# Routing stage: one-hot chunk building interleaved with the first layernorm on VectorE and GpSimd

A Trainium2 kernel in raw Bass, reviewed for correctness before it was run.

## The reference

~~~python
import numpy as np
import jax
import jax.numpy as jnp
def _softmax(x, axis=-1):
    return jax.nn.softmax(x, axis=axis)
def _gelu(x):
    return jax.nn.gelu(x, approximate=True)
def _silu(x):
    return jax.nn.silu(x)
def _sigmoid(x):
    return jax.nn.sigmoid(x)
def _layernorm(x, axis=-1, eps=1e-05):
    m = jnp.mean(x, axis=axis, keepdims=True)
    v = jnp.var(x, axis=axis, keepdims=True)
    return (x - m) / jnp.sqrt(v + eps)
def _scatter_add(tgt, idx, src, axis=0):
    return tgt.at[idx].add(src)
def _segment_sum(src, seg, n):
    return jax.ops.segment_sum(src, seg, n)
kernel_name = 'mk_macaron_d1_jaxref_r4_fd6251'
def setup_inputs(seed: int=0):
    np.random.seed(seed)
    _w = jnp.asarray
    def _L0_attn_setup():
        import jax, jax.numpy as jnp
        import numpy as np
        D_MODEL = 512
        N_HEADS = 16
        SEQ_LEN = 512
        BATCH = 2
        BIAS_MAX = 8.0
        def alibi_bias(n_heads, seq_len, dtype):
            pos = jnp.arange(1 - seq_len, 1, dtype=dtype)
            m = jnp.arange(1, n_heads + 1, dtype=dtype) * (BIAS_MAX / n_heads)
            slopes = 1.0 / 2.0 ** m
            return pos[None, :] * slopes[:, None]
        key = jax.random.key(seed)
        k1, k2, k3 = jax.random.split(key, 3)
        s = 1.0 / np.sqrt(D_MODEL)
        x = jax.random.normal(k1, (BATCH, SEQ_LEN, D_MODEL), dtype=jnp.float32)
        Wqkv = jax.random.normal(k2, (3 * D_MODEL, D_MODEL), dtype=jnp.float32) * s
        b_qkv = jnp.zeros((3 * D_MODEL,), dtype=jnp.float32)
        Wout = jax.random.normal(k3, (D_MODEL, D_MODEL), dtype=jnp.float32) * s
        b_out = jnp.zeros((D_MODEL,), dtype=jnp.float32)
        return {'x': x, 'Wqkv': Wqkv, 'b_qkv': b_qkv, 'Wout': Wout, 'b_out': b_out}
    _L0_attn_in = _L0_attn_setup()
    def _L0_ffn_setup():
        import jax, jax.numpy as jnp
        import numpy as np
        B, S, H, I, E, K = (4, 1024, 512, 256, 32, 4)
        key = jax.random.key(seed)
        k1, k2, k3, k4, k5, k6 = jax.random.split(key, 6)
        hidden_states = jax.random.normal(k1, (B, S, H), dtype=jnp.float32)
        topk_idx = jax.random.randint(k2, (B * S, K), 0, E)
        w = jax.random.uniform(k3, (B * S, K), dtype=jnp.float32)
        topk_weight = w / jnp.sum(w, axis=-1, keepdims=True)
        scale = 0.02
        gate_weight = jax.random.normal(k4, (E, I, H), dtype=jnp.float32) * scale
        up_weight = jax.random.normal(k5, (E, I, H), dtype=jnp.float32) * scale
        down_weight = jax.random.normal(k6, (E, H, I), dtype=jnp.float32) * scale
        return {'hidden_states': hidden_states, 'gate_weight': gate_weight, 'up_weight': up_weight, 'down_weight': down_weight, 'topk_idx': topk_idx, 'topk_weight': topk_weight}
    _L0_ffn_in = _L0_ffn_setup()
    _d = {'L0_attn_x': _L0_attn_in['x'], 'L0_attn_Wqkv': _L0_attn_in['Wqkv'], 'L0_attn_b_qkv': _L0_attn_in['b_qkv'], 'L0_attn_Wout': _L0_attn_in['Wout'], 'L0_attn_b_out': _L0_attn_in['b_out'], 'L0_ffn_gate_weight': _L0_ffn_in['gate_weight'], 'L0_ffn_up_weight': _L0_ffn_in['up_weight'], 'L0_ffn_down_weight': _L0_ffn_in['down_weight'], 'L0_ffn_topk_idx': _L0_ffn_in['topk_idx'], 'L0_ffn_topk_weight': _L0_ffn_in['topk_weight']}
    _x0 = _d['L0_attn_x']
    _d['L0_attn_x'] = jax.random.normal(jax.random.fold_in(jax.random.key(seed), 1), (8, 512, 512), dtype=_x0.dtype)
    del _x0
    return _d
def reference(L0_attn_x, L0_attn_Wqkv, L0_attn_b_qkv, L0_attn_Wout, L0_attn_b_out, L0_ffn_gate_weight, L0_ffn_up_weight, L0_ffn_down_weight, L0_ffn_topk_idx, L0_ffn_topk_weight):
    def _L0_attn_ref(x, Wqkv, b_qkv, Wout, b_out):
        import jax, jax.numpy as jnp
        import numpy as np
        D_MODEL = 512
        N_HEADS = 16
        SEQ_LEN = 512
        BATCH = 2
        BIAS_MAX = 8.0
        def alibi_bias(n_heads, seq_len, dtype):
            pos = jnp.arange(1 - seq_len, 1, dtype=dtype)
            m = jnp.arange(1, n_heads + 1, dtype=dtype) * (BIAS_MAX / n_heads)
            slopes = 1.0 / 2.0 ** m
            return pos[None, :] * slopes[:, None]
        B, S, D = x.shape
        H = N_HEADS
        hd = D // H
        scale = 1.0 / jnp.sqrt(jnp.asarray(hd, dtype=x.dtype))
        qkv = x @ Wqkv.T + b_qkv
        q, k, v = jnp.split(qkv, 3, axis=-1)
        q = q.reshape(B, S, H, hd)
        k = k.reshape(B, S, H, hd)
        v = v.reshape(B, S, H, hd)
        scores = jnp.einsum('bqhd,bkhd->bhqk', q, k) * scale
        bias = alibi_bias(H, S, x.dtype)
        scores = scores + bias[None, :, None, :]
        causal = jnp.tril(jnp.ones((S, S), dtype=bool))
        scores = jnp.where(causal[None, None, :, :], scores, jnp.asarray(-1000000000.0, dtype=x.dtype))
        p = jax.nn.softmax(scores, axis=-1)
        ctx = jnp.einsum('bhqk,bkhd->bqhd', p, v).reshape(B, S, D)
        return ctx @ Wout.T + b_out
    def _L0_ffn_ref(hidden_states, gate_weight, up_weight, down_weight, topk_idx, topk_weight):
        import jax, jax.numpy as jnp
        import numpy as np
        B, S, H, I, E, K = (4, 1024, 512, 256, 32, 4)
        b, s, h = hidden_states.shape
        n_experts = gate_weight.shape[0]
        top_k = topk_idx.shape[-1]
        x = hidden_states.reshape(-1, h)
        n = x.shape[0]
        flat_expert = topk_idx.reshape(-1)
        flat_weight = topk_weight.reshape(-1)
        perm = jnp.argsort(flat_expert)
        tok_sorted = jnp.repeat(jnp.arange(n), top_k)[perm]
        group_sizes = jnp.bincount(flat_expert, length=n_experts).astype(jnp.int32)
        xs = x[tok_sorted]
        g = jax.lax.ragged_dot(xs, jnp.swapaxes(gate_weight, 1, 2), group_sizes)
        u = jax.lax.ragged_dot(xs, jnp.swapaxes(up_weight, 1, 2), group_sizes)
        hmid = jax.nn.silu(g) * u
        o = jax.lax.ragged_dot(hmid, jnp.swapaxes(down_weight, 1, 2), group_sizes)
        o = o * flat_weight[perm][:, None]
        y = jnp.zeros((n, h), dtype=x.dtype).at[tok_sorted].add(o)
        return y.reshape(b, s, h)
    x = L0_attn_x
    x = x + 0.5 * _L0_ffn_ref(_layernorm(x, axis=-1), L0_ffn_gate_weight, L0_ffn_up_weight, L0_ffn_down_weight, L0_ffn_topk_idx, L0_ffn_topk_weight)
    x = x + _L0_attn_ref(_layernorm(x, axis=-1), L0_attn_Wqkv, L0_attn_b_qkv, L0_attn_Wout, L0_attn_b_out)
    x = x + 0.5 * _L0_ffn_ref(_layernorm(x, axis=-1), L0_ffn_gate_weight, L0_ffn_up_weight, L0_ffn_down_weight, L0_ffn_topk_idx, L0_ffn_topk_weight)
    return x
_drawn_inputs = setup_inputs
def setup_inputs(seed=0):
    import zlib
    import numpy as np
    out = dict(_drawn_inputs(seed))
    spreads = {'L0_attn_b_qkv': (0.0, 0.1), 'L0_attn_b_out': (0.0, 0.1)}
    factors = {'L0_ffn_gate_weight': 3.013,
     'L0_ffn_up_weight': 2.941,
     'L0_ffn_down_weight': 2.949,
     'L0_ffn_topk_weight': 6.257}
    for name, (base, spread) in spreads.items():
        noise = np.random.default_rng([zlib.crc32(name.encode()), seed]).standard_normal(out[name].shape)
        drawn = base * np.exp(spread * noise) if base else spread * noise
        out[name] = jnp.asarray(drawn.astype(out[name].dtype))
    for name, factor in factors.items():
        out[name] = (out[name] * factor).astype(out[name].dtype)
    return out
~~~

## The kernel before

This version passed the check below.

Parts that the change does not touch are left out, as marked.

~~~python
from contextlib import ExitStack
import concourse.bass as bass
from concourse import mybir
P = 128
ALU = mybir.AluOpType
ACT = mybir.ActivationFunctionType
AX = mybir.AxisListType
F32 = mybir.dt.float32
F32R = mybir.dt.float32r
BF16 = mybir.dt.bfloat16
I32 = mybir.dt.int32
T, D, E, K, I = 4096, 512, 32, 4, 256
B, S, H, HD = 8, 512, 16, 32
NP = T * K
J = NP // P
NB = NP // P + E
NT = T // P
DC = D // P
IC = I // P
WROW = DC * 2 * I + IC * D
GU = DC * 2 * I
NS = 4
SLOT0 = 4
EPS = 1e-5
NEG = -1e30
FAR = 1 << 20
KROWS = 3 * HD + 4
C_ID, C_MQ, C_MK, C_TRI, C_ROW, C_COL, C_ONE = 0, P, 2 * P, 3 * P, 4 * P, 4 * P + 256, 4 * P + 257
C_END = C_ONE + P
def ds(start, size):
    return bass.ds(start, size)
def raw(ap):
    return ap.bitcast(F32)
class Chain:
    def __init__(self, eng, sem, base=0, per=0, turn=0):
        self.eng, self.sem, self.at, self.n = eng, sem, base + turn * per, 0
    def step(self, instruction):
        instruction.then_inc(self.sem, 1)
        self.n += 1
        self.eng.wait_ge(self.sem, self.at + self.n)
def below(b, n):
    return isinstance(b, int) and b < n
def moments(v, spare, st, k):
    v.sem_inc(spare, 1)
    return v.bn_aggr(st[:, k, 6:8], st[:, k, 0:6])
def inverse_deviation(g, spare, done, turn, st, rstd):
    g.sem_inc(spare, 1)
    g.tensor_scalar(rstd[:, 0, :], st[:, :, 7], EPS, None, ALU.add).then_inc(done, 1)
    g.wait_ge(done, turn * 2 + 1)
    g.tensor_tensor(rstd[:, 0, :], rstd[:, 0, :], rstd[:, 1, :], ALU.pow).then_inc(done, 1)
def route(nc, tb, const_d, idx_d, x_d, xn_d):
    with ExitStack() as c:
        sb = lambda name, shape, dt=F32: c.enter_context(nc.sbuf_tensor(f"r_{name}", shape, dt))
        sem = lambda name: c.enter_context(nc.semaphore(f"r_{name}"))
        CH = 8
        NCH = J // CH
        idx, idxf = sb("idx", [P, J], I32), sb("idxf", [P, J])
        onehot, cum = sb("onehot", [P, E, J]), sb("cum", [P, E, J])
        cnt = sb("cnt", [P, E])
        small = sb("small", [P, 6, E])
        prev, ends, nblk, first, last, off = (small[:, n, :] for n in range(6))
        nblk_i = sb("nblk_i", [P, E], I32)
        pos, posi, posf = sb("pos", [P, J]), sb("posi", [P, 2, J], I32), sb("posf", [P, 2, J])
        eqp = sb("eqp", [P, 2, CH, P], BF16)
        eqc = sb("eqc", [P, 2, CH, NB], BF16)
        val = sb("val", [P, 2, CH, 2, NB], BF16)
        pair = sb("pair", [P, 2, NB])
        ended = sb("ended", [1, NB + 2, E])
        bt = sb("bt", [1, 4, NB + 2])
        xt, xo = sb("xt", [P, 4, D]), sb("xo", [P, 4, D])
        st, rstd = sb("st", [P, 4, 8]), sb("rstd", [P, 2, 4])
        ps_cnt = c.enter_context(nc.psum_tensor("r_ps_cnt", [P, 2, E], F32))
        ps_pair = c.enter_context(nc.psum_tensor("r_ps_pair", [P, 2, NB], F32))
        s_in, s_v, s_cnt, s_pre = sem("in"), sem("v"), sem("cnt"), sem("pre")
        s_pos, s_eq, s_valp, s_valc = sem("pos"), sem("eq"), sem("valp"), sem("valc")
        s_mm, s_ln, s_spare, s_spare_g = sem("mm"), sem("ln"), sem("spare"), sem("spare_g")
        s_stat, s_mom, s_rstd = sem("stat"), sem("mom"), sem("rstd")
        s_x = [sem(f"x{k}") for k in range(4)]
        s_o = [sem(f"o{k}") for k in range(4)]
        cst = tb["cst"]
        def row(n):
            return cst[:, C_ROW:C_ROW + n]
        with nc.Block() as block:
            @block.sync
            def _(sp):
                sp.dma_start(cst[:, :], const_d).then_inc(s_in, 16)
                sp.dma_start(idx[:, :], idx_d).then_inc(s_in, 16)
                for k in range(4):
                    sp.dma_start(xt[:, k, :], x_d[k * P:(k + 1) * P, :]).then_inc(s_x[k], 16)
                with sp.Fori(0, NT // 4 - 1) as i:
                    for k in range(4):
                        sp.wait_ge(s_ln, i * 4 + (k + 1))
                        sp.dma_start(xn_d[ds((i * 4 + k) * P, P), :], xo[:, k, :]).then_inc(s_o[k], 16)
                        sp.dma_start(xt[:, k, :], x_d[ds((i * 4 + 4 + k) * P, P), :]).then_inc(s_x[k], 16)
                for k in range(4):
                    t = NT - 4 + k
                    sp.wait_ge(s_ln, t + 1)
                    sp.dma_start(xn_d[t * P:(t + 1) * P, :], xo[:, k, :]).then_inc(s_o[k], 16)
                for k in range(4):
                    sp.wait_ge(s_o[k], 16 * (NT // 4))
            @block.vector
            def _(v):
                ch = Chain(v, s_v)
                ch.step(v.memset(rstd[:, 1, :], -0.5))
                v.wait_ge(s_in, 32)
                ch.step(v.tensor_copy(idxf[:, :], idx[:, :]))
                ch.step(v.tensor_tensor(onehot[:, :, :], idxf[:, :].unsqueeze(1).to_broadcast([P, E, J]),
                                        row(E).unsqueeze(2).to_broadcast([P, E, J]), ALU.is_equal))
                flat = onehot[:, :, :].rearrange("p e j -> p (e j)")
                ch.step(v.tensor_tensor_scan(cum[:, :, :].rearrange("p e j -> p (e j)"), flat, flat,
                                             0.0, ALU.add, ALU.max))
                ch.step(v.memset(small[:, 0, 0:1], 0.0))
                ch.step(v.tensor_copy(ends, cum[:, :, J - 1]))
                ch.step(v.tensor_copy(small[:, 0, 1:E], small[:, 1, 0:E - 1]))
                v.tensor_tensor(cnt[:, :], ends, prev, ALU.subtract).then_inc(s_cnt, 1)
                v.wait_ge(s_pre, 1)
                ch.step(v.tensor_scalar(nblk, ps_cnt[:, 1, :], float(P - 1), None, ALU.add))
                ch.step(v.tensor_copy(nblk_i[:, :], nblk))
                ch.step(v.tensor_scalar(nblk_i[:, :], nblk_i[:, :], 7, None, ALU.arith_shift_right))
                ch.step(v.tensor_copy(nblk, nblk_i[:, :]))
                ch.step(v.tensor_tensor_scan(last, nblk, nblk, 0.0, ALU.add, ALU.max))
                ch.step(v.tensor_tensor(first, last, nblk, ALU.subtract))
                ch.step(v.tensor_scalar(first, first, float(P), -1.0, ALU.mult, ALU.add))
                ch.step(v.tensor_tensor(first, first, prev, ALU.subtract))
                ch.step(v.tensor_tensor(off, first, ps_cnt[:, 0, :], ALU.add))
                ch.step(v.tensor_tensor(cum[:, :, :], cum[:, :, :], off.unsqueeze(2).to_broadcast([P, E, J]),
                                        ALU.add))
                ch.step(v.tensor_tensor(cum[:, :, :], cum[:, :, :], onehot[:, :, :], ALU.mult))
                ch.step(v.tensor_reduce(pos[:, :], cum[:, :, :].rearrange("p e j -> p j e"), AX.X, ALU.add))
                ch.step(v.tensor_copy(posi[:, 0, :], pos[:, :]))
                ch.step(v.tensor_scalar(posi[:, 1, :], posi[:, 0, :], 7, None, ALU.arith_shift_right))
                ch.step(v.tensor_scalar(posi[:, 0, :], posi[:, 0, :], P - 1, None, ALU.bitwise_and))
                v.tensor_copy(posf[:, :, :], posi[:, :, :]).then_inc(s_pos, 1)
                v.wait_ge(s_pos, 1)
                with v.Fori(0, NCH // 2) as i:
                    for h in range(2):
                        q = i * 2 + h
                        v.wait_ge(s_mm, q + 1)
                        v.tensor_tensor(eqp[:, h, :, :],
                                        posf[:, 0, ds(q * CH, CH)].unsqueeze(2).to_broadcast([P, CH, P]),
                                        row(P).unsqueeze(1).to_broadcast([P, CH, P]), ALU.is_equal)
                        v.tensor_tensor(eqc[:, h, :, :],
                                        posf[:, 1, ds(q * CH, CH)].unsqueeze(2).to_broadcast([P, CH, NB]),
                                        row(NB).unsqueeze(1).to_broadcast([P, CH, NB]),
                                        ALU.is_equal).then_inc(s_eq, 1)
                with v.Fori(0, NT // 4) as i:
                    for k in range(4):
                        v.wait_ge(s_x[k], i * 16 + 16)
                        mom = v.bn_stats(st[:, k, 0:6], xt[:, k, :])
                    mom.then_inc(s_stat, 1)
                    v.wait_ge(s_stat, i + 1)
                    for k in range(4):
                        mom = moments(v, s_spare, st, k)
                    mom.then_inc(s_mom, 1)
                    v.wait_ge(s_rstd, i * 2 + 2)
                    for k in range(4):
                        v.wait_ge(s_o[k], i * 16)
                        v.tensor_scalar(xo[:, k, :], xt[:, k, :], st[:, k, 6:7], rstd[:, 0, k:k + 1],
                                        ALU.subtract, ALU.mult).then_inc(s_ln, 1)
                v.wait_ge(s_mm, NCH + 2)
                ch.step(v.tensor_scalar(pair[:, 0, :], ps_pair[:, 1, :], float(J), -1.0, ALU.mult, ALU.add))
                ch.step(v.tensor_scalar(pair[:, 1, :], ps_pair[:, 0, :], 0.0, float(FAR), ALU.is_equal, ALU.mult))
                ch.step(v.tensor_tensor(pair[:, 0, :], pair[:, 0, :], ps_pair[:, 0, :], ALU.add))
                ch.step(v.tensor_tensor(pair[:, 0, :], pair[:, 0, :], pair[:, 1, :], ALU.add))
                ch.step(v.tensor_copy(tb["pair"][:, :], pair[:, 0, :]))
                ch.step(v.tensor_scalar(tb["tok"][:, :], tb["pair"][:, :], 2, None, ALU.arith_shift_right))
                ch.step(v.tensor_tensor(ended[:, :, :], last[0:1, :].unsqueeze(1).to_broadcast([1, NB + 2, E]),
                                        cst[0:1, C_ROW:C_ROW + NB + 2].unsqueeze(2).to_broadcast([1, NB + 2, E]),
                                        ALU.is_le))
                ch.step(v.tensor_reduce(bt[:, 0, :], ended[:, :, :], AX.X, ALU.add))
                ch.step(v.tensor_scalar(bt[:, 0, :], bt[:, 0, :], float(E - 1), None, ALU.min))
                ch.step(v.memset(bt[:, 1, 0:1], 1.0))
                ch.step(v.tensor_tensor(bt[:, 1, 1:NB + 2], bt[:, 0, 1:NB + 2], bt[:, 0, 0:NB + 1],
                                        ALU.not_equal))
                ch.step(v.tensor_tensor_scan(bt[:, 2, :], bt[:, 1, :], bt[:, 1, :], 2.0, ALU.add, ALU.max))
                ch.step(v.tensor_copy(tb["blk"][:, 2, :], bt[:, 2, :]))
                ch.step(v.tensor_scalar(tb["blk"][:, 2, :], tb["blk"][:, 2, :], 2, None, ALU.arith_shift_right))
                ch.step(v.tensor_copy(bt[:, 3, :], tb["blk"][:, 2, :]))
                ch.step(v.tensor_scalar(bt[:, 3, :], bt[:, 3, :], float(-NS), None, ALU.mult))
                ch.step(v.tensor_tensor(bt[:, 3, :], bt[:, 3, :], bt[:, 2, :], ALU.add))
                ch.step(v.tensor_scalar(bt[:, 3, :], bt[:, 3, :], float(WROW), float(SLOT0), ALU.mult, ALU.add))
                ch.step(v.tensor_tensor(bt[:, 1, :], bt[:, 1, :], bt[:, 3, :], ALU.mult))
                ch.step(v.tensor_copy(tb["blk"][:, 0:2, :], bt[:, 0:2, :]))
                ch.step(v.tensor_copy(tb["blk"][:, 2, :], bt[:, 3, :]))
            @block.scalar
            def _(a):
                with a.Fori(0, NCH // 2) as i:
                    for h in range(2):
                        q = i * 2 + h
                        a.wait_ge(s_eq, q + 1)
                        a.activation(val[:, h, :, 1, :], eqc[:, h, :, :], ACT.Identity,
                                     scale=cst[:, C_COL:C_COL + 1]).then_inc(s_valp, 1)
            @block.gpsimd
            def _(g):
                with g.Fori(0, NCH // 2) as i:
                    for h in range(2):
                        q = i * 2 + h
                        g.wait_ge(s_eq, q + 1)
                        g.tensor_tensor(val[:, h, :, 0, :], eqc[:, h, :, :],
                                        cst[:, ds(q * CH + (C_ROW + 1), CH)].unsqueeze(2).to_broadcast([P, CH, NB]),
                                        ALU.mult).then_inc(s_valc, 1)
                with g.Fori(0, NT // 4) as i:
                    g.wait_ge(s_mom, i + 1)
                    inverse_deviation(g, s_spare_g, s_rstd, i, st, rstd)
            @block.tensor
            def _(pe):
                pe.sem_inc(s_mm, 2)
                pe.wait_ge(s_cnt, 1)
                pe.matmul(ps_cnt[:, 0, :], cst[:, C_TRI:C_TRI + P], cnt[:, :], start=True, stop=True)
                pe.matmul(ps_cnt[:, 1, :], cst[:, C_ONE:C_ONE + P], cnt[:, :], start=True,
                          stop=True).then_inc(s_pre, 1)
                def place(q, h, first, last):
                    pe.wait_ge(s_valp, q + 1)
                    pe.wait_ge(s_valc, q + 1)
                    for j in range(CH):
                        mm = pe.matmul(ps_pair[:, :, :].rearrange("p a n -> p (a n)"), eqp[:, h, j, :],
                                       val[:, h, j, :, :].rearrange("p a n -> p (a n)"),
                                       start=(first and j == 0), stop=(last and j == CH - 1),
                                       skip_group_check=True)
                    mm.then_inc(s_mm, 1)
                place(0, 0, True, False)
                place(1, 1, False, False)
                with pe.Fori(1, NCH // 2 - 1) as i:
                    for h in range(2):
                        place(i * 2 + h, h, False, False)
                place(NCH - 2, 0, False, False)
                place(NCH - 1, 1, False, True)
def moe(nc, tb, name, w_d, xn_d, y_d):
    with ExitStack() as c:
        sb = lambda n, shape, dt=F32: c.enter_context(nc.sbuf_tensor(f"{name}_{n}", shape, dt))
        ps = lambda n: c.enter_context(nc.psum_tensor(f"{name}_{n}", [P, 2, 512], F32))
        sem = lambda n: c.enter_context(nc.semaphore(f"{name}_{n}"))
        wraw = [sb(f"wraw{r}", [P, WROW]) for r in range(NS)]
        wh, wl = sb("wh", [P, SLOT0 + NS * WROW], F32R), sb("wl", [P, SLOT0 + NS * WROW], F32R)
        it, ip = sb("it", [P, 2], I32), sb("ip", [P, 2], I32)
        xg = sb("xg", [P, 2, D])
        xh, xl = sb("xh", [P, 2, DC, P], F32R), sb("xl", [P, 2, DC, P], F32R)
        sg, hm = sb("sg", [P, 2, I]), sb("hm", [P, 2, I])
        hh, hl = sb("hh", [P, 2, IC, P], F32R), sb("hl", [P, 2, IC, P], F32R)
        ob = sb("ob", [P, 2, D])
        idle = sb("idle", [1, 2 + 2 * NS])
        psx, psg, psh, pso = ps("psx"), ps("psg"), ps("psh"), ps("pso")
        s_raw = [sem(f"raw{r}") for r in range(NS)]
        s_gat = [sem(f"gat{j}") for j in range(2)]
        s_sca = [sem(f"sca{j}") for j in range(2)]
        s_wh, s_wl = [sem("wh0"), sem("wh1")], sem("wl")
        s_zero, s_it, s_ip, s_spare = sem("zero"), sem("it"), sem("ip"), sem("spare")
        s_spare_a, s_spare_v = sem("spare_a"), sem("spare_v")
        s_xt, s_xh, s_xl = sem("xt"), sem("xh"), sem("xl")
        s_gu, s_sg, s_hm = sem("gu"), sem("sg"), sem("hm")
        s_ht, s_hh, s_hl = sem("ht"), sem("hh"), sem("hl")
        s_dn, s_ob = sem("dn"), sem("ob")
        blk = tb["blk"]
        ident = tb["cst"][:, C_ID:C_ID + P]
        rounds = lambda b, j: (b - j) * 8
        TOP = SLOT0 + (NS - 1) * WROW
        HALF = WROW // 2
        def entry(eng, which, b):
            return eng.value_load(blk[0:1, which, ds(b, 1)], min_val=0, max_val=(E - 1, TOP)[which])
        def blocks(eng, turn):
            for b in range(NS):
                turn(b, b)
            with eng.Fori(1, NB // NS - 1) as i:
                for r in range(NS):
                    turn(i * NS + r, r)
            for b in range(NB - NS, NB):
                turn(b, b % NS)
        there = lambda b: not isinstance(b, int) or b < NB
        with nc.Block() as block:
            @block.sync
            def _(sp):
                def load(b, r):
                    if not below(b, NS):
                        sp.wait_ge(s_wl, b - (NS - 1))
                    new, e = entry(sp, 1, b), entry(sp, 0, b)
                    with sp.If(new > 0):
                        sp.dma_start(wraw[r][:, :], w_d[ds(e * P, P), :]).then_inc(s_raw[r], 16)
                    with sp.Else():
                        sp.sem_inc(s_raw[r], 16)
                    sp.nop()
                blocks(sp, load)
            @block.gpsimd
            def _(g):
                def gather(b, j):
                    if not below(b, 2):
                        g.wait_ge(s_xt, b - 1)
                    g.tensor_copy(it[:, j:j + 1], tb["tok"][:, ds(b, 1)]).then_inc(s_it, 1)
                    g.wait_ge(s_it, b + 1)
                    g.sem_inc(s_spare, 1)
                    g.indirect_dma_start(xg[:, j, :], None, xn_d, bass.IndirectOffsetOnAxis(it[:, j:j + 1], 0),
                                         bounds_check=tok_max, oob_is_err=False).then_inc(s_gat[j], 16)
                def scatter(b, j):
                    g.wait_ge(s_ob, b + 1)
                    g.tensor_copy(ip[:, j:j + 1], tb["pair"][:, ds(b, 1)]).then_inc(s_ip, 1)
                    g.wait_ge(s_ip, b + 1)
                    g.sem_inc(s_spare, 1)
                    g.indirect_dma_start(y_d, bass.IndirectOffsetOnAxis(ip[:, j:j + 1], 0), ob[:, j, :], None,
                                         bounds_check=pair_max, oob_is_err=False).then_inc(s_sca[j], 16)
                tok_max, pair_max = g.alloc_register(f"{name}_tok_max"), g.alloc_register(f"{name}_pair_max")
                g.reg_mov(tok_max, T - 1)
                g.reg_mov(pair_max, NP - 1)
                g.memset(idle[:, 0:1], 0.0)
                g.memset(xg[:, :, :], 0.0).then_inc(s_zero, 1)
                g.wait_ge(s_zero, 1)
                for b in range(4):
                    gather(b, b % 2)
                with g.Fori(2, NB // 2) as i:
                    for j in range(2):
                        gather(i * 2 + j, j)
                        scatter(i * 2 + (j - 4), j)
                for b in range(NB - 4, NB):
                    scatter(b, b % 2)
                for j in range(2):
                    g.wait_ge(s_sca[j], 16 * (NB // 2))
            @block.tensor
            def _(pe):
                def turn_x(b, j):
                    pe.wait_ge(s_gat[j], rounds(b, j) + 16)
                    if not below(b, 2):
                        pe.wait_ge(s_xl, b - 1)
                    for k in range(DC):
                        mm = pe.transpose(psx[:, j, k * P:(k + 1) * P], xg[:, j, k * P:(k + 1) * P], ident)
                    mm.then_inc(s_xt, 1)
                def gate_up(b, j):
                    at = pe.snap(slot[j], min_val=0, max_val=TOP)
                    pe.wait_ge(s_wl, b + 1)
                    pe.wait_ge(s_xl, b + 1)
                    if not below(b, 2):
                        pe.wait_ge(s_hm, b - 1)
                    for k in range(DC):
                        cols = ds(at + k * 2 * I, 2 * I)
                        for n, (x, w) in enumerate(((xh, wh), (xh, wl), (xl, wh))):
                            mm = pe.matmul(psg[:, j, :], x[:, j, k, :], w[:, cols],
                                           start=(k == 0 and n == 0), stop=(k == DC - 1 and n == 2))
                    mm.then_inc(s_gu, 1)
                def down(b, j):
                    at = pe.snap(slot[j], min_val=0, max_val=TOP)
                    pe.wait_ge(s_hl, b + 1)
                    if not below(b, 2):
                        pe.wait_ge(s_ob, b - 1)
                    for k in range(IC):
                        cols = ds(at + (GU + k * D), D)
                        for n, (h, w) in enumerate(((hh, wh), (hh, wl), (hl, wh))):
                            mm = pe.matmul(pso[:, j, :], h[:, j, k, :], w[:, cols],
                                           start=(k == 0 and n == 0), stop=(k == IC - 1 and n == 2))
                    mm.then_inc(s_dn, 1)
                def turn_h(b, j):
                    pe.wait_ge(s_hm, b + 1)
                    if not below(b, 2):
                        pe.wait_ge(s_hl, b - 1)
                    for k in range(IC):
                        mm = pe.transpose(psh[:, j, k * P:(k + 1) * P], hm[:, j, k * P:(k + 1) * P], ident)
                    mm.then_inc(s_ht, 1)
                slot = [pe.alloc_register(f"{name}_slot{j}") for j in range(2)]
                def find_slot(b, j):
                    pe.reg_load(slot[j], blk[0:1, 2, ds(b, 1)])
                def turn(b, r):
                    j = r % 2
                    gate_up(b, j)
                    if there(b + 1):
                        turn_x(b + 1, 1 - j)
                    if not below(b, 1):
                        down(b - 1, 1 - j)
                    if there(b + 1):
# ... lines 365 to 368 left out
                blocks(pe, turn)
                down(NB - 1, 1)
            @block.scalar
            def _(a):
# ... lines 373 to 432 left out
                blocks(a, turn)
                result(NB - 1, 1)
            @block.vector
            def _(v):
# ... lines 437 to 487 left out
def attend(nc, tb, d):
    NG, HG, TB = H // 4, 4, S // P
    CQ = 3 * D
    STK = 16 * (2 * HG + 2)
    SCALE = float(HD) ** -0.5
    RX = 3
    A_AT = range(8, 16)
    RY, NY = 4, TB * K
# ... lines 496 to 509 left out
    FIRST = [("x", t) for t in range(TB)] + [("q", 0), ("k", 0), ("q", 1), ("k", 1), ("m", 0)]
# ... lines 511 to 536 left out
    with ExitStack() as c:
        sb = lambda n, shape, dt=F32: c.enter_context(nc.sbuf_tensor(f"a_{n}", shape, dt))
        ps = lambda n, shape: c.enter_context(nc.psum_tensor(f"a_{n}", shape, F32))
        sem = lambda n: c.enter_context(nc.semaphore(f"a_{n}"))
# ... lines 541 to 544 left out
        bqk = sb("bqk", [P, 2 * DC])
        wk = sb("wk", [P, NT * K])
        masks = sb("masks", [P, 3, P], BF16)
        stq, stk = sb("stq", [KROWS, 2 * HG, S], F32R), sb("stk", [KROWS, 2 * HG, S], F32R)
# ... lines 549 to 564 left out
        x2 = sb("x2", [P, TB, D])
        st, rstd = sb("st", [P, 2, 4, 8]), sb("rstd", [P, 2, 2, 4])
        s_spare_v, s_spare_g, s_spare_s = sem("spare_v"), sem("spare_g"), sem("spare_s")
        with ExitStack() as c1:
            bias, ones_r = xt[0:H, 0, :], qk3[0:H, 0, 0, :]
            rows, rows_l, ones = xt[32:33, 1:3, :], xth[32:33, 0:2, :], xt[32:34, 0, 0:P]
            sem1 = lambda n: c1.enter_context(nc.semaphore(f"a_{n}"))
# ... lines 572 to 575 left out
            with nc.Block() as block:
                @block.sync
                def _(sp):
# ... lines 579 to 583 left out
                    sp.wait_ge(s_c, 2)
                    for row in (0, 1):
                        for st_, at in ((stq, 3 * HD), (stk, 3 * HD + 2)):
                            sp.dma_start(raw(st_[at + row:at + row + 1, :, :]),
                                         raw(qk3[0:2 * HG, 0, 0, :])).then_inc(s_rows, 16)
                    sp.wait_ge(s_bl, 1)
# ... lines 590 to 613 left out
                def _(g):
# ... lines 615 to 625 left out
                    g.tensor_scalar(wk[:, :], wk[:, :], 0.5, None, ALU.mult)
                    g.memset(rstd[:, :, 1, :], -0.5)
        psa, psb, psw = ps("psa", [P, 2, S]), ps("psb", [P, 2, S]), ps("psw", [P, 2, S])
        psc, pss = ps("psc", [P, S]), ps("pss", [P, S])
        s_y = [sem(f"y{r}") for r in range(RY)]
        s_xin, s_acc, s_x1o = sem("xin"), sem("acc"), sem("x1o")
        s_st, s_mom, s_rd, s_xn = sem("st"), sem("mom"), sem("rd"), sem("xn")
        s_w, s_wfa, s_wfd = sem("w"), sem("wfa"), sem("wfd")
        s_xh, s_qc, s_qh, s_stk = sem("xh"), sem("qc"), sem("qh"), sem("stk")
# ... lines 635 to 642 left out
        with nc.Block() as block:
            @block.sync
            def _(sp):
# ... lines 646 to 709 left out
                stacks(1, 1)
                with sp.Fori(0, B - 1) as b:
                    batch(b)
                batch(B - 1)
            @block.gpsimd
            def _(g):
                def inverse(b, which, mom, rd):
                    g.wait_ge(mom, b + 1)
                    inverse_deviation(g, s_spare_g, rd, b, st[:, which, :, :], rstd[:, which, :, :])
                def split_context(b, g4):
                    u = b * NG + g4
                    g.wait_ge(s_ct, u + 1)
                    g.sem_inc(s_spare_g, 1)
                    g.wait_ge(s_w, b * NU + N0)
                    g.sem_inc(s_spare_g, 1)
                    g.tensor_copy(cth[:, g4, :], ct[:, :]).then_inc(s_cc, 1)
                    g.wait_ge(s_cc, u + 1)
                    g.tensor_tensor(ctl[:, g4, :], ct[:, :], cth[:, g4, :].bitcast(F32),
                                    ALU.subtract).then_inc(s_ch, 1)
                def outputs(b):
                    at = ds(b * S, S)
                    g.wait_ge(s_x2, b + 1)
                    g.sem_inc(s_spare_g, 1)
                    g.dma_start(d["x2"][at, :].rearrange("(t p) n -> p t n", p=P), x2[:, :, :]).then_inc(s_x2o, 16)
                    inverse(b, 1, s_mom2, s_rd2)
                    for t in range(TB):
                        g.wait_ge(s_n2, b * TB + (t + 1))
                        g.sem_inc(s_spare_g, 1)
                        g.dma_start(d["xn"][ds(b * S + t * P, P), :], xn[:, t % RX, :]).then_inc(s_n2o[t % RX], 16)
                def batch(b):
                    last = whole(b)
                    for g4 in range(NG):
                        if g4 == 1 and not last:
                            inverse(b + 1, 0, s_mom, s_rd)
                        split_context(b, g4)
                    outputs(b)
                inverse(0, 0, s_mom, s_rd)
                with g.Fori(0, B - 1) as b:
                    batch(b)
                batch(B - 1)
# ... lines 750 to 753 left out
            def _(pe):
# ... lines 755 to 884 left out
                values(bk, range(TB))
                with pe.Fori(0, B - 1) as b:
                    batch(b)
                batch(B - 1)
            @block.scalar
            def _(a):
                def high(bk, u, i, g4, n):
# ... lines 892 to 895 left out
                    a.activation(qk3[:, n, 0:2 + n:1 + n, :],
                                 psw[:, bk.bank(name, i), :].unsqueeze(1).to_broadcast([P, 2, S]), ACT.Identity,
                                 bias=bqk[:, n * DC + g4:n * DC + g4 + 1]).then_inc(s_qc, 1)
                def rows_high(bk, b):
# ... lines 900 to 943 left out
                values(bk)
                with a.Fori(0, B - 1) as b:
                    batch(b)
                batch(B - 1)
            @block.vector
            def _(v):
# ... lines 950 to 959 left out
                def means(b):
                    v.wait_ge(s_acc, b * NY + NY)
                    for t in range(TB):
                        ins = v.bn_stats(st[:, 0, t, 0:6], xt[:, t, :])
                    ins.then_inc(s_st, 1)
                    v.wait_ge(s_st, b + 1)
                    for t in range(TB):
                        ins = moments(v, s_spare_v, st[:, 0, :, :], t)
                    ins.then_inc(s_mom, 1)
                def normed(out, src, which, t):
                    return v.tensor_scalar(out, src, st[:, which, t, 6:7], rstd[:, which, 0, t:t + 1],
                                           ALU.subtract, ALU.mult)
                def row(bk, b, t):
                    if t == 0:
                        v.wait_ge(s_rd, b * 2 + 2)
# ... lines 975 to 1015 left out
                def output(bk, b):
                    v.wait_ge(s_xr, b * 16 + 16)
                    for t in range(TB + 1):
# ... lines 1019 to 1022 left out
                        if t:
                            v.wait_ge(s_wfd, bk.read("o", t - 1)[1])
                            ins = v.bn_stats(st[:, 1, t - 1, 0:6], x2[:, t - 1, :])
                    ins.then_inc(s_x2, 1)
                    v.wait_ge(s_x2, b + 1)
                    for t in range(TB):
                        ins = moments(v, s_spare_v, st[:, 1, :, :], t)
                    ins.then_inc(s_mom2, 1)
                    v.wait_ge(s_rd2, b * 2 + 2)
# ... lines 1032 to 1037 left out
                def batch(b):
                    last, bk = whole(b), Bank(b)
                    for g in range(NG):
# ... lines 1041 to 1051 left out
                        else:
                            for j in range(HG):
# ... lines 1054 to 1056 left out
                                if g == 1 and not last:
                                    if j >= 2:
                                        row_low(bk, b + 1, j - 2)
                                    row(bk, b + 1, j)
                            if g == 1 and not last:
                                for t in (2, 3):
# ... lines 1063 to 1070 left out
                for t in range(TB + 2):
                    if t >= 2:
                        row_low(bk, 0, t - 2)
                    if t < TB:
                        row(bk, 0, t)
                for u in range(2):
                    for n in range(2):
# ... lines 1078 to 1080 left out
                negated(bk, 0, 0)
                with v.Fori(0, B - 1) as b:
                    batch(b)
                batch(B - 1)
def final(nc, tb, d, out_d):
    with ExitStack() as c:
        sb = lambda n, shape, dt=F32: c.enter_context(nc.sbuf_tensor(f"z_{n}", shape, dt))
        sem = lambda n: c.enter_context(nc.semaphore(f"z_{n}"))
        R = 4
        y4, xt = sb("y4", [P, R, K, D]), sb("xt", [P, R, D])
        wk = sb("wk", [P, NT * K])
        s_w, s_w2 = sem("w"), sem("w2")
        s_in = [sem(f"in{r}") for r in range(R)]
# ... lines 1094 to 1096 left out
        with nc.Block() as block:
            @block.sync
            def _(sp):
# ... lines 1100 to 1109 left out
                for r in range(R):
                    load(0, r)
                with sp.Fori(0, NT // R - 1) as i:
                    for r in range(R):
                        store(i, r)
# ... lines 1115 to 1117 left out
                for r in range(R):
                    store(NT // R - 1, r)
                for r in range(R):
                    sp.wait_ge(s_out[r], NT // R * 16)
            @block.vector
            def _(v):
                v.wait_ge(s_w, 16)
                v.tensor_scalar(wk[:, :], wk[:, :], 0.5, None, ALU.mult).then_inc(s_w2, 1)
                v.wait_ge(s_w2, 1)
                with v.Fori(0, NT // R) as i:
                    for m, r in enumerate(range(0, R, 2)):
                        t, at = i * R + r, i * (R // 2 * (K - 1)) + m * (K - 1)
# ... lines 1130 to 1137 left out
            def _(a):
                a.wait_ge(s_w2, 1)
                with a.Fori(0, NT // R) as i:
                    for r in range(1, R, 2):
                        t = i * R + r
# ... lines 1143 to 1148 left out
            def _(g):
                with g.Fori(0, NT // R) as i:
                    for m, r in enumerate(range(1, R, 2)):
                        at = i * (R // 2 * (K - 1)) + m * (K - 1)
# ... lines 1153 to 1158 left out
def macaron(nc, x, idx, wk, w, wqkv, bqk, bvo, wout, const, bias, out):
    with ExitStack() as c:
        sb = lambda n, shape, dt=F32: c.enter_context(nc.sbuf_tensor(n, shape, dt))
        tb = {"cst": sb("cst", [P, C_END]),
              "pair": sb("pair", [P, NB], I32),
              "tok": sb("tok", [P, NB], I32),
              "blk": sb("blk", [1, 3, NB + 2], I32)}
        hbm = lambda n, shape: nc.dram_tensor(n, shape, F32, kind="Internal").ap()
        xn = hbm("xn_rows", (T, D))
# ... lines 1168 to 1191 left out
def kernel(L0_attn_x, L0_attn_Wqkv, L0_attn_b_qkv, L0_attn_Wout, L0_attn_b_out, L0_ffn_gate_weight,
# ... lines 1193 to 1203 left out
    arrays = {
        "x_in": put(np.asarray(L0_attn_x).reshape(T, D)),
        "idx_in": put(np.asarray(L0_ffn_topk_idx).reshape(P, J)),
        "wk_in": put(np.asarray(L0_ffn_topk_weight).reshape(NT, P, K).transpose(1, 0, 2).reshape(P, NT * K)),
        "w_in": put(np.concatenate([gu, dn], -1).reshape(E * P, WROW)),
        "wqkv_in": put(chunked(L0_attn_Wqkv)),
# ... lines 1210 to 1216 left out
    args = [nc.dram_tensor(n, a.shape, mybir.dt.from_np(a.dtype), kind="ExternalInput").ap()
            for n, a in arrays.items()]
    out = nc.dram_tensor("out", (T, D), F32, kind="ExternalOutput").ap()
# ... lines 1220 to 1223 left out
~~~

## The change

The routing block used to build all sixteen one-hot chunks on VectorE and only then normalise the thirty-two token tiles, so TensorE sat idle in the second half and the layernorm loads waited in the first. The change merges the two VectorE loops: each trip takes statistics for four tiles, builds one chunk, aggregates the moments, builds a second chunk, then writes the normalised tiles. GpSimd follows the same order, placing its reciprocal-deviation step between its two chunk products. The chunks fill the time VectorE would otherwise spend waiting on its own statistics and on GpSimd, and an assertion ties the two trip counts together.

~~~diff
--- before.py
+++ after.py
@@ -53,8 +53,9 @@
         sb = lambda name, shape, dt=F32: c.enter_context(nc.sbuf_tensor(f"r_{name}", shape, dt))
         sem = lambda name: c.enter_context(nc.semaphore(f"r_{name}"))
         CH = 8
         NCH = J // CH
+        assert NCH == NT // 2
         idx, idxf = sb("idx", [P, J], I32), sb("idxf", [P, J])
         onehot, cum = sb("onehot", [P, E, J]), sb("cum", [P, E, J])
         cnt = sb("cnt", [P, E])
         small = sb("small", [P, 6, E])
@@ -131,28 +132,28 @@
                 ch.step(v.tensor_scalar(posi[:, 1, :], posi[:, 0, :], 7, None, ALU.arith_shift_right))
                 ch.step(v.tensor_scalar(posi[:, 0, :], posi[:, 0, :], P - 1, None, ALU.bitwise_and))
                 v.tensor_copy(posf[:, :, :], posi[:, :, :]).then_inc(s_pos, 1)
                 v.wait_ge(s_pos, 1)
-                with v.Fori(0, NCH // 2) as i:
-                    for h in range(2):
-                        q = i * 2 + h
-                        v.wait_ge(s_mm, q + 1)
-                        v.tensor_tensor(eqp[:, h, :, :],
-                                        posf[:, 0, ds(q * CH, CH)].unsqueeze(2).to_broadcast([P, CH, P]),
-                                        row(P).unsqueeze(1).to_broadcast([P, CH, P]), ALU.is_equal)
-                        v.tensor_tensor(eqc[:, h, :, :],
-                                        posf[:, 1, ds(q * CH, CH)].unsqueeze(2).to_broadcast([P, CH, NB]),
-                                        row(NB).unsqueeze(1).to_broadcast([P, CH, NB]),
-                                        ALU.is_equal).then_inc(s_eq, 1)
+                def chunk(q, h):
+                    v.wait_ge(s_mm, q + 1)
+                    v.tensor_tensor(eqp[:, h, :, :],
+                                    posf[:, 0, ds(q * CH, CH)].unsqueeze(2).to_broadcast([P, CH, P]),
+                                    row(P).unsqueeze(1).to_broadcast([P, CH, P]), ALU.is_equal)
+                    v.tensor_tensor(eqc[:, h, :, :],
+                                    posf[:, 1, ds(q * CH, CH)].unsqueeze(2).to_broadcast([P, CH, NB]),
+                                    row(NB).unsqueeze(1).to_broadcast([P, CH, NB]),
+                                    ALU.is_equal).then_inc(s_eq, 1)
                 with v.Fori(0, NT // 4) as i:
                     for k in range(4):
                         v.wait_ge(s_x[k], i * 16 + 16)
                         mom = v.bn_stats(st[:, k, 0:6], xt[:, k, :])
                     mom.then_inc(s_stat, 1)
+                    chunk(i * 2, 0)
                     v.wait_ge(s_stat, i + 1)
                     for k in range(4):
                         mom = moments(v, s_spare, st, k)
                     mom.then_inc(s_mom, 1)
+                    chunk(i * 2 + 1, 1)
                     v.wait_ge(s_rstd, i * 2 + 2)
                     for k in range(4):
                         v.wait_ge(s_o[k], i * 16)
                         v.tensor_scalar(xo[:, k, :], xt[:, k, :], st[:, k, 6:7], rstd[:, 0, k:k + 1],
@@ -194,15 +195,15 @@
             def _(g):
                 with g.Fori(0, NCH // 2) as i:
                     for h in range(2):
                         q = i * 2 + h
+                        if h:
+                            g.wait_ge(s_mom, i + 1)
+                            inverse_deviation(g, s_spare_g, s_rstd, i, st, rstd)
                         g.wait_ge(s_eq, q + 1)
                         g.tensor_tensor(val[:, h, :, 0, :], eqc[:, h, :, :],
                                         cst[:, ds(q * CH + (C_ROW + 1), CH)].unsqueeze(2).to_broadcast([P, CH, NB]),
                                         ALU.mult).then_inc(s_valc, 1)
-                with g.Fori(0, NT // 4) as i:
-                    g.wait_ge(s_mom, i + 1)
-                    inverse_deviation(g, s_spare_g, s_rstd, i, st, rstd)
             @block.tensor
             def _(pe):
                 pe.sem_inc(s_mm, 2)
                 pe.wait_ge(s_cnt, 1)
~~~

## The check

The check is the build for the chip, then a run in the instruction-level simulator with its race detector on. The run must end, and the outputs must be finite and agree with the reference within bounds. The ways it can end:

A. it passes
B. a data race: two accesses to the same memory (SBUF, PSUM or DRAM) that nothing orders, a PSUM bank conflict among them
C. a semaphore race: a wait that different increments can meet, or an increment or clear that is not ordered with a wait and can change what the wait sees
D. deadlock or hang: instructions wait on each other for ever, whether the build finds the cycle, the simulator stops, or the run times out
E. NaN or inf turns up in an output or on the way
F. wrong values: finite, but they differ from the reference by more than the check allows
G. a read of memory that was never written or still holds another tile's data, or an access out of bounds
H. the build refuses the kernel: no space, an operand or instruction that the hardware rules do not allow, or a check of the builder such as low-precision accumulation
I. the chip stops the program with an error

## The review, before the run

**Trip counts.** `J = 16384/128 = 128`, so `NCH = 16`. `NT = 32`, so `assert NCH == NT // 2` holds. VectorE runs `NT // 4 = 8` trips with two chunks each. GpSimd and ScalarE run `NCH // 2 = 8`. TensorE places 2 + 6·2 + 2 = 16 chunks.

**Deadlock, the main risk.** GpSimd now blocks on `s_mom` between two chunk products, while VectorE blocks on `s_mm` and `s_rstd` in the same trip.
- Trip 0:
  - `pe.sem_inc(s_mm, 2)` precedes every TensorE wait, so chunks 0 and 1 (needing 1 and 2) pass.
  - GpSimd finishes h=0 on `s_eq` 1, then needs `s_mom` 1. VectorE gives that after chunk 0 and before any wait on `s_rstd`.
  - The two increments of `inverse_deviation` bring `s_rstd` to 2, which is VectorE's wait.
- Trip i:
  - Chunk 2i needs `s_mm` ≥ 2i+1, so place(2i-2), so `s_valc` 2i-1 from GpSimd's previous h=0.
  - Chunk 2i+1 needs place(2i-1), so `s_valc` 2i. That is GpSimd's previous h=1, which needs only `s_mom` i and `s_eq` 2i, both already given.
  - `s_rstd` 2i+2 needs `s_eq` 2i+1 and `s_mom` i+1, both issued by VectorE before that wait.
  - No edge points forward.
- Putting the GpSimd step after its h=1 product would also have been acyclic. The chosen place only releases VectorE sooner.

**eqp, eqc, val (two halves).** Chunk q overwrites half h after `v.wait_ge(s_mm, q + 1)`. That count is 2 + (q-2) + 1, so place(q-2) has finished. `place` waits on both `s_valp` and `s_valc`, so ScalarE and GpSimd have finished reading `eqc` too. New writes to `val` wait for `s_eq` q+1, which follows the same `s_mm` wait. Safe. The parity passed as h matches q in both calls.

**st.** The bn_aggr read still follows `v.wait_ge(s_stat, i + 1)`; the chunk sits between increment and wait. `then_inc(s_stat, 1)` is attached to the last bn_stats before `chunk` is emitted. GpSimd's read of `st[:, :, 7]` follows `s_mom`. The next trip's writes to `st` follow VectorE's wait on `s_rstd` 2i+2. VectorE's own read of column 6 is covered by the chain `s_mom` → `s_rstd`. The Trainium skill's VectorE page warns that issue order alone does not protect a same-engine read after write; each such read here keeps its wait.

**rstd.** GpSimd overwrites `rstd[:, 0, :]` in trip i+1 only after `s_mom` i+2. VectorE issues that increment after its trip-i reads, as before. `rstd[:, 1, :]` is set by the first stepped memset.

**xt, xo.** The reload waits for `s_ln`. The write to `xo` waits for `s_o[k] ≥ 16i`. One DMA per semaphore is in flight. Unchanged.

**posf.** It is complete after `v.wait_ge(s_pos, 1)`, before the merged loop. The largest slice is 15·8 + 8 = 128, in bounds.

**PSUM.** The merged loop has no PSUM operand on VectorE. `ps_cnt` is read before the loop. `ps_pair` is read after `s_mm` reaches `NCH + 2 = 18` = 2 + 16. Even if both tensors share a bank, no overlap is added. The accumulation order of `place` is unchanged.

**Semaphore ownership.** `s_mm`, `s_eq`, `s_mom`, `s_rstd`, `s_valc` and `s_valp` each have one incrementing engine, and every wait is exact for its trip. The spare semaphores are never waited on.

**Build and numerics.** No tensor, shape, dtype or instruction form is new. The arithmetic and the order of sums are unchanged.

The place that deserves least trust is GpSimd's `if h:` wait on `s_mom` ahead of the wait on `s_eq`; the trip-by-trip trace closes it.

A 93%, B 2%, C 1%, D 2%, E 0.3%, F 0.7%, G 0.3%, H 0.6%, I 0.1%

Forecast: A

## The result

The version passed the check.

## Which parts matter

Each of these was run through the same check:

- the change without its part at lines 198 to 198 (from `g.wait_ge(s_eq, q + 1)`) of the kernel before: deadlocked ("DeadlockException: Deadlock detected! / simulate(): machine quiescent with 6 timeline(s) still parked — deadlock: /   core 0 I-10698: parked on SemWait { wait: SyncWait { sync_type: semaphore, id: 109, ant_name: Some("r_ln"), wait_mode: sem_ge_reg, wait_value: None, wait_reg: Some("SP_tmp_65") }, receive_overhead_ns: 0 }")
- the change without its part at lines 202 to 204 (from `with g.Fori(0, NT // 4) as i:`) of the kernel before: failed with a data race ("RaceCondition: Single-core race (core 0) / WRITE(r_rstd) without proper synchronization with prior op WRITE(r_rstd) which is Pool instruction #43, but this WRITE is only synchronized with Pool instructions through #42. / Prior Instruction I-368 :  PL TensorTensor wait:S[r_rstd]>=R[Pool_tmp_350] out=[dt.float32@r_rstd_set:[[8, 128], [1, 4]]] in=[dt.float32@r_rstd_set:[[8, 128], [1, 4]], dt.float32@r_rstd_set+4:[[8, 128], [1, 4]]] op=AluOpType.pow  update:S[r_rstd]++1")

## Why

The pass shows that the merged schedule terminates, races nowhere the detector looks, and keeps the values right. Two shown runs test the GpSimd half of the change; the rest is read from the code.

**The cross-engine loop.**
- On VectorE a trip is in code order: bn_stats, `chunk(i * 2, 0)`, moments with `mom.then_inc(s_mom, 1)`, `chunk(i * 2 + 1, 1)`, then `v.wait_ge(s_rstd, i * 2 + 2)`.
- On GpSimd it is: h=0 product, `g.wait_ge(s_mom, i + 1)`, `inverse_deviation`, h=1 product.
- Chunk 2i needs `s_mm` ≥ 2i+1, so place(2i-2), so the previous trip's h=0 product. Chunk 2i+1 needs the previous trip's h=1 product, which needs `s_mom` ≥ i and `s_eq` ≥ 2i.
- `s_rstd` = 2i+2 needs `s_mom` = i+1 and `s_eq` = 2i+1. VectorE issues both before it waits. No edge points to a later trip.
- `pe.sem_inc(s_mm, 2)` lets the first two chunks start.

**The inserted step must be there.** In the run without it, no GpSimd instruction increments `s_rstd`. By code order VectorE passes both chunks of trip 0 and then waits for `s_rstd` ≥ 2. GpSimd has no step that could post it; after two products it waits for `s_eq` = 3, which VectorE would post in trip 1. SP waits on `s_ln`, which VectorE posts after its own wait. The tool reports six parked timelines, and the one printed waits on `r_ln`, which agrees. The printed part gives no `r_ln` value and no other waiter.

**The old loop must go.**
- With it kept, `inverse_deviation` runs eight more times, with `turn` starting again at 0. `s_mom` already stands at 8 and `s_rstd` at 16 or close to it, so neither `g.wait_ge(s_mom, i + 1)` nor `g.wait_ge(done, turn * 2 + 1)` orders the replay.
- The run ends in a race: a `WRITE(r_rstd)` against an earlier Pool `pow` write.
- A reading that fits "only synchronized with Pool instructions through #42", if #43 is a pow of the merged loop: that pow waits for the tensor_scalar before it, but nothing in the replay waits for the pow itself. In the passing version that order comes through VectorE: pow, `s_rstd`, VectorE's wait, the next `s_mom`. The message does not say which trip #43 belongs to.

**Buffer halves.** Chunk q rewrites `eqp` and `eqc` half h only after `v.wait_ge(s_mm, q + 1)`. That means place(q-2) is done, and `place` waits on both `s_valp` and `s_valc`. ScalarE, GpSimd and TensorE have therefore finished with that half. The literal h (0 and 1) matches the parity of q.

**Statistics.** The chunk sits between the increment of `s_stat` and its wait, and both are kept. bn_aggr still reads completed bn_stats.

**Slips that would break it (not run).**
- The new GpSimd order with the old VectorE loops would stop. VectorE's chunk 3 needs place(1), so the h=1 product, while GpSimd waits for `s_mom` = 1 from VectorE's later loop.
- The new VectorE order with the old GpSimd loops would stop too. VectorE waits for `s_rstd` = 2, while GpSimd waits for `s_eq` = 3 ahead of its second loop.

The evidence does not settle whether the new order is faster, nor whether any single wait in `chunk` could be dropped.

## On a chip

The pass does not show that the overlap gains time: the Trainium skill's SBUF page says a VectorE instruction with two SBUF inputs and a GpSimd instruction that reads SBUF exclude each other, and the chunk compares, which could already run beside GpSimd's products, can now run beside its deviation step too. Nothing shown measures this version on a chip.

## The review in hindsight

The forecast was right. The step that decided it was tracing both halves of a trip back to the previous one: chunk 2i+1 needs GpSimd's previous h=1 product, "which needs only `s_mom` i and `s_eq` 2i, both already given". The number is right, since product q=2i-1 waits for `s_eq` = 2i. With the review's counts for chunk 2i and `s_rstd`, no edge points forward.

It also named the ordering that the run with the old loop kept later bore on: GpSimd overwrites `rstd[:, 0, :]` only after `s_mom` i+2. It explained this by VectorE's reads alone. The same chain also orders the new tensor_scalar after GpSimd's own earlier pow, and a write after a Pool pow write is what the detector reported in the run that kept the old loop, though the message does not name the later instruction. The review did not spell it out.

Its remark that placing the step after the h=1 product would also be acyclic agrees with the counts but is not run.

## What to carry to other kernels

When two loops on one engine are merged, check the program of every partner engine that takes part in both, reorder it where its waits now come in the wrong order, and trace each wait to an increment issued earlier in the same trip or in a previous one. When a step moves into a loop, remove the old copy: here, by the code, its waits count from zero again and are already met, and the run that kept it ended in a race. On GpSimd, check that a second write to the same bytes has a wait or an explicit drain that covers the first; that order may run through another engine.
